# A change to a kernel

A Trainium2 kernel in raw Bass. Each change is traced through the code before it is run; then its result is given, and at the end why.

## The inputs

The reference program's inputs, by name, type and shape:

~~~text
x: float32 [1250, 768]
src: int32 [20000]
dst: int32 [20000]
edge_weight1: float32 [20000, 1]
L0_gnn_W_ah: float32 [768, 768]
L0_gnn_b_ah: float32 [768]
L0_gnn_W0: float32 [768, 768]
L0_gnn_a_src0: float32 [4, 192]
L0_gnn_a_dst0: float32 [4, 192]
L0_gnn_b0: float32 [768]
L0_gnn_W1: float32 [768, 768]
L0_gnn_a_src1: float32 [4, 192]
L0_gnn_a_dst1: float32 [4, 192]
L0_gnn_b1: float32 [768]
L0_gnn_W2: float32 [768, 768]
L0_gnn_a_src2: float32 [4, 192]
L0_gnn_a_dst2: float32 [4, 192]
L0_gnn_b2: float32 [768]
L0_gnn_W_out: float32 [2304, 768]
L0_gnn_b_out: float32 [768]
L0_mix_Wq: float32 [768, 768]
L0_mix_Wk: float32 [768, 768]
L0_mix_Wv: float32 [768, 768]
L0_mix_Wo: float32 [768, 768]
L0_mix_proj: float32 [256, 64]
L0_ffn_q_w: float32 [768, 768]
L0_ffn_q_b: float32 [768]
L0_ffn_k_w: float32 [768, 768]
L0_ffn_k_b: float32 [768]
L0_ffn_ao_w: float32 [768, 768]
L0_ffn_ao_b: float32 [768]
L0_ffn_recipe: float32 [96, 32]
L0_ffn_ctx_pat: float32 [96, 12]
L0_ffn_basis_emb: float32 [32, 768]
L0_ffn_basis_A: float32 [32, 768, 64]
L0_ffn_vout_w: float32 [64, 768]
L0_ffn_vout_b: float32 [768]
L0_ffn_up_w: float32 [768, 384]
L0_ffn_up_b: float32 [384]
L0_ffn_down_w: float32 [384, 768]
L0_ffn_down_b: float32 [768]
L0_ffn_n1_g: float32 [768]
L0_ffn_n1_b: float32 [768]
L0_ffn_n2_g: float32 [768]
L0_ffn_n2_b: float32 [768]
~~~

## The kernel

This version passes the check below. Parts that the changes do not touch are left out, as marked.

~~~python
from contextlib import ExitStack
import concourse.bass as bass
from concourse import mybir
F32 = mybir.dt.float32
# ... lines 5 to 10 stand in the diff
N, D = 1250, 768
T, NT = 125, 10
KT = D // 128
HALF = D // 2
# ... lines 15 to 17 left out
GH, GC, GL = 4, 192, 3
GI = GL * GH
MH, DH = 12, 64
MP = MH // 2
M = 256
NB, RANK, NN = 32, 64, 96
FF = 384
FJ = FF // 128
LN_EPS = 1e-5
MIX_EPS = 1e-4
NEG = -1e30
CHUNKS = [(0, 512), (512, 512), (1024, 226)]
# ... lines 30 to 32 left out
        self.eng, self.sem, self.n, self.i, self.per, self.start = eng, sem, 0, None, 0, 0
    def mark(self, ins):
        ins.then_inc(self.sem, 1)
        self.n += 1
    def settle(self):
        self.eng.wait_ge(self.sem, self.n if self.i is None else self.i * self.per + self.n)
    def step(self, ins):
        self.mark(ins)
        self.settle()
    def enter(self, i, per):
        self.i, self.per, self.start = i, per, self.n
    def leave(self, times):
        assert self.n - self.start == self.per, (self.n - self.start, self.per)
        self.n, self.i = self.start + self.per * times, None
# ... lines 47 to 50 left out
def node_view(x):
    return x.rearrange("(t p) d -> p t d", p=T)
def norm_stats(v, tally, src, stats, mv, veps):
    for t in range(NT):
        for c in range(2):
            tally.mark(v.bn_stats(stats[:, t, 6 * c:6 * c + 6], src[:, t, c * HALF:(c + 1) * HALF]))
    tally.settle()
    for t in range(NT):
        tally.mark(v.bn_aggr(mv[:, t, :], stats[:, t, :]))
    tally.settle()
    return v.tensor_scalar(veps[:, :], mv[:, :, 1], LN_EPS, None, ALU.add)
# ... lines 62 to 69 left out
        sb = lambda n, s, d=F32: ctx.enter_context(nc.sbuf_tensor(n, s, d))
        ps = lambda n, s: ctx.enter_context(nc.psum_tensor(n, s, F32))
        sem = g.sem
        x = sb("fr_x", [T, NT, D])
        wv = sb("fr_wv", [128, KT, D])
        stage = sb("fr_stage", [128, 2, KT, T])
        stats, mv = sb("fr_stats", [T, NT, 12]), sb("fr_mv", [T, NT, 2])
        veps, std, rstd = (sb(f"fr_{n}", [T, NT]) for n in ("veps", "std", "rstd"))
# ... lines 78 to 83 left out
        before = sb("fr_before", [T, T])
# ... lines 85 to 95 left out
        var_ok, std_ok, xn_ok = sem("fr_var"), sem("fr_std"), sem("fr_xn_ok")
        tr_ok, st_ok, xnT_ok, v_ok, v_out = (sem(f"fr_{n}") for n in ("tr_ok", "st_ok", "xnT_ok", "v_ok", "v_out"))
# ... lines 98 to 226 left out
        sb = lambda n, s, d=F32: ctx.enter_context(nc.sbuf_tensor("mx_" + n, s, d))
        ps = lambda n, s: ctx.enter_context(nc.psum_tensor("mx_" + n, s, F32))
        sem = lambda n: g.sem("mx_" + n)
# ... lines 230 to 233 left out
        halves = sb("halves", [128, 128])
        ones2 = sb("ones2", [2, T])
        kT, qT, sq = sb("kT", [128, N]), sb("qT", [128, N]), sb("sq", [128, N])
        dk, dq = sb("dk", [T, NT, 2]), sb("dq", [T, NT, 2])
        kf = sb("kf", [T, NT, 2 * M])
# ... lines 239 to 241 left out
        qf = sb("qf", [T, 3, 2 * M])
        qfT = sb("qfT", [128, 2, 4, T])
        mo = sb("mo", [T, NT, D])
        stage = sb("stage", [128, 2, KT, T])
# ... lines 246 to 251 left out
        kdd, kf_ok, kmax_ok, kmT, gd_ok, kmB, kb_ok = (sem(n) for n in ("kdd", "kf_ok", "kmax_ok", "kmT", "gd_ok", "kmB", "kb_ok"))
# ... lines 253 to 296 left out
                def linear(w):
                    for a, n in CHUNKS:
                        for k in range(KT):
                            ins = e.matmul(LQ[:, a:a + n], w[:, k], g.xnT[:, k, a:a + n], start=(k == 0), stop=(k == KT - 1))
                    return ins
# ... lines 302 to 478 left out
def lift(nc, g):
    with ExitStack() as ctx:
        sb = lambda n, s, d=F32: ctx.enter_context(nc.sbuf_tensor("li_" + n, s, d))
        ps = lambda n, s: ctx.enter_context(nc.psum_tensor("li_" + n, s, F32))
        sem = lambda n: g.sem("li_" + n)
# ... lines 484 to 491 left out
        rows = sb("rows", [2 * GI, N])
# ... lines 493 to 496 left out
        top, topd = sb("top", [T, 2, NT]), sb("topd", [T, NT, GI])
# ... lines 498 to 500 left out
        A, B, C = ps("A", [128, 3 * 512]), ps("B", [128, 3 * 512]), ps("C", [128, 2, 512])
# ... lines 502 to 507 left out
        b_in, rows_sent, uv_sent = sem("b_in"), sem("rows_sent"), sem("uv_sent")
# ... lines 509 to 693 left out
        sb = lambda n, s, d=F32: ctx.enter_context(nc.sbuf_tensor("gr_" + n, s, d))
        ps = lambda n, s: ctx.enter_context(nc.psum_tensor("gr_" + n, s, F32))
        sem = lambda n: g.sem("gr_" + n)
        tile = lambda t: slice(t * T, (t + 1) * T)
        cnt = sb("cnt", [T, NT, N])
        ub, vb = sb("ub", [T, 2, N]), sb("vb", [T, 2, N])
        h = sb("h", [T, 2, NT, HC])
        ring = sb("ring", [T, RING, N])
        bias = sb("bias", [T, GI * GC])
# ... lines 703 to 705 left out
        cnt_in, b_in = sem("cnt_in"), sem("b_in")
# ... lines 707 to 808 left out
def join(nc, g):
    KO = GL * KT
    with ExitStack() as ctx:
        sb = lambda n, s, d=F32: ctx.enter_context(nc.sbuf_tensor("jo_" + n, s, d))
        ps = lambda n, s: ctx.enter_context(nc.psum_tensor("jo_" + n, s, F32))
        sem = lambda n: g.sem("jo_" + n)
        w = sb("w", [128, KO, D])
        node = sb("node", [T, 2, GL * D])
        xt, mt = sb("xt", [T, 2, D]), sb("mt", [T, 2, D])
        bias = sb("bias", [T, D])
        stage = sb("stage", [128, 2, KO, T])
# ... lines 820 to 825 stand in the diff
            @block.sync
            def _(sp):
                def fetch(n, p):
                    rows = bass.ds(n * T, T)
                    sp.dma_start(node[:, p], g.node[rows, :]).then_inc(in_[p], 16)
                    sp.dma_start(xt[:, p], g.x[rows, :]).then_inc(in_[p], 16)
# ... lines 832 to 880 left out
            def _(e):
                e.wait_ge(b_in, 16)
                with e.Fori(0, NT // 2) as i:
                    for p in range(2):
                        n = i * 2 + p
                        e.wait_ge(in_[p], i * 48 + 48)
                        e.tensor_tensor(xt[:, p], xt[:, p], mt[:, p], ALU.add).then_inc(xm_ok, 1)
                        e.wait_ge(mm, n + 1)
                        e.wait_ge(x_ok, n)
                        e.tensor_tensor(tmp[:, p].rearrange("p (c n) -> p c n", c=2), O[0:T, p, :, 0:HALF],
                                        bias[:].rearrange("p (c n) -> p c n", c=2), ALU.add).then_inc(pre_ok, 1)
                        e.wait_ge(pre_ok, n + 1)
# ... lines 893 to 901 stand in the diff
        sem = lambda n: g.sem("ro_" + n)
        stats, mv, mv2 = sb("stats", [T, NT, 12]), sb("mv", [T, NT, 2]), sb("mv2", [T, NT, 2])
        veps, std, rstd, tmp = (sb(n, [T, NT]) for n in ("veps", "std", "rstd", "tmp"))
        gain, shift = sb("gain", [128, KT]), sb("shift", [128, KT])
        recipe, rmax, rsum, rrec = sb("recipe", [NN, NB]), sb("rmax", [NN, 1]), sb("rsum", [NN, 1]), sb("rrec", [NN, 1])
        pat, gate, gated = sb("pat", [NN, MH]), sb("gate", [NN, 1]), sb("gated", [NN, NN])
        ones = sb("ones", [NN, T])
        gateB = sb("gateB", [T, NN])
        bemb = sb("bemb", [NB, D])
        recT = sb("recT", [NB, NN])
        nemb = sb("nemb", [128, KT, NN])
        basis = sb("basis", [128, KT, NB, RANK])
        vw, vb = sb("vw", [RANK, D]), sb("vb", [T, D])
        z = sb("z", [T, 2, D])
        stage = sb("stage", [128, 2, KT, T])
        fin, rep, ex, sel = (sb(n, [T, NN]) for n in ("fin", "rep", "ex", "sel"))
        top, ntop, ssum, srec = sb("top", [T, 8]), sb("ntop", [T, 1]), sb("ssum", [T, 1]), sb("srec", [T, 1])
        selT = sb("selT", [NN, T])
        mixw = sb("mixw", [T, NB])
        pw = sb("pw", [T, NB, RANK])
        vs = sb("vs", [T, 128])
        vsT = sb("vsT", [RANK, T])
        TR, PR, S1, S2 = ps("TR", [128, 2, 512]), ps("PR", [128, NG, 512]), ps("S1", [128, 512]), ps("S2", [128, 512])
        gs_in, small_in, bas_in, vw_in = sem("gs_in"), sem("small_in"), sem("bas_in"), sem("vw_in")
        var_ok, std_ok, ones_ok, dve, act = sem("var_ok"), sem("std_ok"), sem("ones_ok"), sem("dve"), sem("act")
# ... lines 927 to 933 stand in the diff
        with nc.Block() as block:
            @block.sync
            def _(sp):
                sp.dma_start(recipe[:], g.ffn_recipe).then_inc(small_in, 16)
                sp.dma_start(pat[:], g.ffn_ctx_pat).then_inc(small_in, 16)
                sp.dma_start(bemb[:], g.ffn_basis_emb).then_inc(small_in, 16)
                for dst, v in ((gain, g.ffn_n1_g), (shift, g.ffn_n1_b)):
                    sp.dma_start(dst[:], v.rearrange("(k p) -> p k", p=128), allow_slow_non_contiguous=True).then_inc(gs_in, 16)
                for k in range(KT):
# ... lines 943 to 948 stand in the diff
                e.memset(g.v[:], 1.0).then_inc(ones_ok, 1)
# ... lines 950 to 957 stand in the diff
                e.wait_ge(small_in, 48)
                e.tensor_reduce(rmax[:], recipe[:], AX.X, ALU.max, negate=True).then_inc(rmax_ok, 1)
                seq.step(e.tensor_reduce(gate[:], pat[:], AX.X, ALU.add))
                e.tensor_scalar(gate[:], gate[:], -1.0 / N, None, ALU.mult).then_inc(pat_ok, 1)
                e.wait_ge(pexp_ok, 1)
                seq.step(e.tensor_scalar(gate[:], gate[:], 1.0, None, ALU.add))
# ... lines 964 to 966 left out
                seq.step(e.reciprocal(rrec[:], rsum[:]))
                e.tensor_scalar(recipe[:], recipe[:], rrec[:], None, ALU.mult).then_inc(rec_ok, 1)
                e.wait_ge(recT_mm, 1)
                e.tensor_copy(recT[:], S1[0:NB, 0:NN]).then_inc(recT_ok, 1)
                e.wait_ge(nemb_mm, 1)
                e.tensor_copy(nemb[:, 0:3], TR[:, 0, 0:3 * NN].rearrange("p (k n) -> p k n", k=3)).then_inc(setup, 1)
# ... lines 973 to 1008 stand in the diff
                        for c in range(NG):
                            e.wait_ge(pr_mm, n * NG + c + 1)
                            e.tensor_tensor(pw[:, c * NPB:(c + 1) * NPB], PR[0:T, c].rearrange("p (n r) -> p n r", r=RANK),
# ... lines 1012 to 1024 stand in the diff
                e.activation(recipe[:], recipe[:], ACT.Exp, bias=rmax[:], accum_out=rsum[:]).then_inc(rexp_ok, 1)
                e.wait_ge(pat_ok, 1)
                e.activation(gate[:], gate[:], ACT.Exp).then_inc(pexp_ok, 1)
                for i in range(2):
# ... lines 1029 to 1048 stand in the diff
                e.transpose(S1[0:NB, 0:NN], recipe[:], g.ident[0:NN, 0:NN]).then_inc(recT_mm, 1)
                e.wait_ge(recT_ok, 1)
                for k in range(KT):
                    ins = e.matmul(TR[:, k // 3, k % 3 * NN:(k % 3 + 1) * NN], bemb[:, k * 128:(k + 1) * 128], recT[:],
                                   start=True, stop=True)
                ins.then_inc(nemb_mm, 1)
                e.wait_ge(gd_ok, 1)
# ... lines 1056 to 1094 stand in the diff
        sb = lambda n, s, d=F32: ctx.enter_context(nc.sbuf_tensor("at_" + n, s, d))
        ps = lambda n, s: ctx.enter_context(nc.psum_tensor("at_" + n, s, F32))
# ... lines 1097 to 1110 stand in the diff
            with e.Fori(0, MP - 1) as m:
                pair(m, False)
            pair(MP - 1, True)
        with nc.Block() as block:
            @block.sync
            def _(sp):
                sp.dma_start(qw[:], weight_view(g.ffn_q_w)[:, :, 0:128]).then_inc(qw_in, 16)
                sp.dma_start(kw[:], weight_view(g.ffn_k_w)[:, :, 0:128]).then_inc(kw_in, 16)
# ... lines 1119 to 1143 stand in the diff
                    e.wait_ge(at_a, m * STEPS + u + 1)
                    e.wait_ge(ao_ok, m * STEPS + max(u - 1, 0))
                    for t in range(NT):
                        ins = e.matmul(O[0:T, u % 2, 0:W2], AT[:, u % 2, t * T:(t + 1) * T], g.v[:, t, bass.ds(m * W2, W2)],
# ... lines 1148 to 1222 stand in the diff
                        if u >= 0:
                            e.wait_ge(av_mm, m * STEPS + u + 1)
                            c = u // NT * (DH + 1)
                            e.reciprocal(rc[:, u % 2:u % 2 + 1], O[0:T, u % 2, c + DH:c + DH + 1]).then_inc(rc_ok, 1)
# ... lines 1227 to 1234 stand in the diff
        sb = lambda n, s, d=F32: ctx.enter_context(nc.sbuf_tensor("ta_" + n, s, d))
# ... lines 1236 to 1241 stand in the diff
        veps, std, rstd, tmp = (sb(n, [T, NT]) for n in ("veps", "std", "rstd", "tmp"))
        stage = sb("stage", [128, 2, KT, T])
# ... lines 1244 to 1249 stand in the diff
            sem(n) for n in ("tr_mm", "st_ok", "mm", "add_ok", "x2_ok", "dve", "var_ok", "std_ok"))
        z_ok, zt_mm, zs_ok, up_mm, u_ok, dn_mm, xt_ok, res_ok = (
            sem(n) for n in ("z_ok", "zt_mm", "zs_ok", "up_mm", "u_ok", "dn_mm", "xt_ok", "res_ok"))
        split = lambda x: x.rearrange("p (c n) -> p c n", c=2)
        with nc.Block() as block:
# ... lines 1255 to 1260 stand in the diff
                    sp.dma_start(dst[:], v.rearrange("(k p) -> p k", p=128), allow_slow_non_contiguous=True).then_inc(b_in, 16)
                sp.dma_start(wu[:], weight_view(g.ffn_up_w)).then_inc(w_in, 16)
                sp.dma_start(wd[:], weight_view(g.ffn_down_w)).then_inc(w_in, 16)
                for p in range(2):
                    sp.dma_start(xt[:, p], g.xj[p * T:(p + 1) * T, :]).then_inc(in_[p], 16)
                with sp.Fori(0, NT // 2 - 1) as i:
# ... lines 1267 to 1321 left out
            def _(e):
# ... lines 1323 to 1333 left out
                with e.Fori(0, NT // 2) as i:
                    for p in range(2):
                        n = i * 2 + p
                        e.wait_ge(zt_mm, n + 1)
                        for k in range(KT):
                            ins = e.activation(stage[:, p, k], TR[:, 0, k // 3, k % 3 * T:(k % 3 + 1) * T], ACT.Identity,
                                               bias=shift[:, k:k + 1], scale=gain[:, k:k + 1])
# ... lines 1341 to 1343 left out
                        for j in range(FJ):
                            ins = e.activation(uT[:, p, j], TR[:, 1, p, j * T:(j + 1) * T], ACT.Gelu, bias=bu[:, j:j + 1])
                        ins.then_inc(u_ok, 1)
            @block.vector
# ... lines 1348 to 1372 stand in the diff
                        e.wait_ge(xt_ok, 2 * n + 2)
                        e.wait_ge(sent[p], i * 16)
                        e.tensor_tensor(split(res[:, p]), O[0:T, p, :, 0:HALF], split(xt[:, p]), ALU.add).then_inc(res_ok, 1)
# ... lines 1376 to 1422 left out
):
# ... lines 1424 to 1470 left out
    scratch = lambda n, s: nc.dram_tensor(n, s, F32, kind="Internal").ap()
    g.table = scratch("edge_table", (CELLS + T, 1))
    g.mix_out = scratch("mixer_out", (N, D))
# ... lines 1474 to 1480 stand in the diff
        g.ident = keep(whole, "ident", [128, 128])
        with nc.cleanup_on_exit(), ExitStack() as gnn:
            g.table_sem, g.scattered = g.sem("table_zeroed"), g.sem("scattered")
            g.asad, g.as02 = keep(gnn, "asad", [T, NT, 2 * GI]), keep(gnn, "as02", [T, NT, GI])
            with ExitStack() as first:
                g.edge_add, g.edge_cell = keep(first, "edge_add", [T, EB]), keep(first, "edge_cell", [T, EB], I32)
                g.xnT = keep(first, "xnT", [128, KT, N])
                with ExitStack() as values:
                    g.v = keep(values, "mix_v", [T, NT, MH * (DH + 1)])
                    front(nc, g)
                    mix(nc, g, range(EB))
# ... lines 1492 to 1507 stand in the diff
    import concourse.bacc as _bacc
# ... lines 1509 to 1520 left out
~~~

## The check

Each version is built for the chip and then run in the instruction-level simulator with its race detector on. The run must end, and the outputs must be finite and agree with the reference within bounds. A version can fail by a data race, a semaphore race, a deadlock, NaN or inf, wrong values, a read of memory that it has not written, or a refusal by the build. The simulator fills memory that was never written with NaN and refuses most reads of bytes that still belong to an earlier tile. The race detector takes semaphore waits and drains, with what follows from them, as order. Queue order serves between TensorE's matmuls and transposes, except in the row-tile case below; on another engine it does not order a compute instruction's write after an earlier compute instruction's read, whatever the distance. It also counts as data races, when nothing orders them, two engines on one PSUM bank and 32-partition quadrant, reads included; two matmuls from different row tiles of one tiling mode into one bank and quadrant; and two Pool instructions in which different Q7 cores both read or both write the same 16 partitions, the cores being counted from each operand's start partition. A wait on an engine's compute instruction covers its earlier compute instructions. Most reads of SBUF or PSUM bytes last written under another tensor's name are refused, padding included.

## Change 1, to the kernel above

~~~diff
--- before.py
+++ after.py
@@ -5,6 +5,7 @@
 I32 = mybir.dt.int32
 U32 = mybir.dt.uint32
 BF16 = mybir.dt.bfloat16
+F32R = mybir.dt.float32r
 ALU = mybir.AluOpType
 ACT = mybir.ActivationFunctionType
 AX = mybir.AxisListType
@@ -820,6 +821,7 @@
         tmp = sb("tmp", [T, 2, D])
         TR, O = ps("TR", [128, 2, 2, 512]), ps("O", [128, 2, 2, 512])
         w_in, b_in = sem("w_in"), sem("b_in")
+        stats_ok = sem("stats_ok")
         in_, sent = [sem("in0"), sem("in1")], [sem("sent0"), sem("sent1")]
         tr_mm, st_ok, mm, xm_ok, pre_ok, x_ok = (sem(n) for n in ("tr_mm", "st_ok", "mm", "xm_ok", "pre_ok", "x_ok"))
         with nc.Block() as block:
@@ -893,9 +895,19 @@
                         e.wait_ge(xm_ok, n + 1)
                         e.scalar_tensor_tensor(out=g.y[:, n, :], in0=tmp[:, p], scalar=0.0, in1=xt[:, p],
                                                op0=ALU.max, op1=ALU.add).then_inc(x_ok, 1)
+                        e.wait_ge(x_ok, n + 1)
+                        for c in range(2):
+                            e.bn_stats(g.stats[:, bass.ds(n, 1), 6 * c:6 * c + 6].rearrange("p a s -> p (a s)"),
+                                       g.y[:, n, c * HALF:(c + 1) * HALF]).then_inc(stats_ok, 1)
+                e.wait_ge(stats_ok, 2 * NT)
 def route(nc, g):
     NG = 4
     NPB = NB // NG
+    def over_tiles(e, pair):
+        pair(0)
+        with e.Fori(1, NT // 2 - 1) as i:
+            pair(i)
+        pair(NT // 2 - 1)
     with ExitStack() as ctx:
         sb = lambda n, s, d=F32: ctx.enter_context(nc.sbuf_tensor("ro_" + n, s, d))
         ps = lambda n, s: ctx.enter_context(nc.psum_tensor("ro_" + n, s, F32))
@@ -927,7 +939,8 @@
         rmax_ok, rexp_ok, rec_ok, pat_ok, pexp_ok, gd_ok = (sem(n) for n in ("rmax_ok", "rexp_ok", "rec_ok", "pat_ok", "pexp_ok", "gd_ok"))
         recT_mm, recT_ok, nemb_mm, gateB_mm, setup = (sem(n) for n in ("recT_mm", "recT_ok", "nemb_mm", "gateB_mm", "setup"))
         z_ok, tr_mm, st_ok, nT_ok, sem_mm, pr_mm = (sem(n) for n in ("z_ok", "tr_mm", "st_ok", "nT_ok", "sem_mm", "pr_mm"))
-        fin_ok = sem("fin_ok")
+        top8_ok, rep_ok, sum_ok = sem("top8_ok"), sem("rep_ok"), sem("sum_ok")
+        fin_ok, y_ok, y_sent = sem("fin_ok"), sem("y_ok"), sem("y_sent")
         top_ok, ex_ok, sel_ok, selT_mm, selT_ok, mixw_mm, mixw_ok, pw_ok, vs_ok, vsT_mm, vsT_ok, v_mm, v_ok = (
             sem(n) for n in ("top_ok", "ex_ok", "sel_ok", "selT_mm", "selT_ok", "mixw_mm", "mixw_ok", "pw_ok", "vs_ok", "vsT_mm",
                              "vsT_ok", "v_mm", "v_ok"))
@@ -943,6 +956,9 @@
                     sp.dma_start(basis[:, k], g.ffn_basis_A[:, k * 128:(k + 1) * 128, :].rearrange("n p r -> p n r")).then_inc(bas_in, 16)
                 sp.dma_start(vw[:], g.ffn_vout_w).then_inc(vw_in, 16)
                 sp.dma_start(vb[:], g.ffn_vout_b.partition_broadcast(T)).then_inc(vw_in, 16)
+                sp.wait_ge(y_ok, NT)
+                sp.dma_start(node_view(g.y_dram), g.y[:]).then_inc(y_sent, 16)
+                sp.wait_ge(y_sent, 16)
             @block.gpsimd
             def _(e):
                 e.memset(ones[:], 1.0).then_inc(ones_ok, 1)
@@ -950,8 +966,12 @@
                 e.memset(vs[:], 0.0).then_inc(ones_ok, 1)
                 with e.Fori(0, NT // 2) as i:
                     for p in range(2):
-                        e.wait_ge(st_ok, (i * 2 + p + 1) * KT)
-                        e.tensor_copy(g.nT[:, :, bass.ds((i * 2 + p) * T, T)], stage[:, p]).then_inc(nT_ok, 1)
+                        n = i * 2 + p
+                        cols = bass.ds(n * T, T)
+                        e.wait_ge(st_ok, (n + 1) * KT)
+                        e.tensor_copy(g.nTh[:, :, cols], stage[:, p]).then_inc(nT_ok, 1)
+                        e.wait_ge(nT_ok, 2 * n + 1)
+                        e.tensor_tensor(g.nTl[:, :, cols], stage[:, p], g.nTh[:, :, cols].bitcast(F32), ALU.subtract).then_inc(nT_ok, 1)
             @block.vector
             def _(e):
                 seq = Tally(e, dve)
@@ -973,36 +993,55 @@
                 e.tensor_copy(nemb[:, 3:6], TR[:, 1, 0:3 * NN].rearrange("p (k n) -> p k n", k=3)).then_inc(setup, 1)
                 e.wait_ge(gateB_mm, 1)
                 e.tensor_copy(gateB[:], S2[0:T, 0:NN]).then_inc(setup, 1)
-                norm_stats(e, seq, g.y, stats, mv, veps).then_inc(var_ok, 1)
+                for t in range(NT):
+                    seq.mark(e.bn_aggr(mv[:, t, :], g.stats[:, t, :]))
+                seq.settle()
+                e.tensor_scalar(veps[:], mv[:, :, 1], LN_EPS, None, ALU.add).then_inc(var_ok, 1)
                 e.wait_ge(std_ok, 1)
                 newton_rstd(e, seq, rstd[:], std[:], veps[:], tmp[:])
                 for t in range(NT):
-                    seq.mark(e.tensor_scalar(g.y[:, t], g.y[:, t], mv[:, t, 0:1], rstd[:, t:t + 1], ALU.subtract, ALU.mult))
-                seq.settle()
+                    e.tensor_scalar(g.y[:, t], g.y[:, t], mv[:, t, 0:1], rstd[:, t:t + 1], ALU.subtract, ALU.mult).then_inc(y_ok, 1)
+                e.wait_ge(y_ok, NT)
                 norm_stats(e, seq, g.y, stats, mv2, veps).then_inc(var_ok, 1)
                 e.wait_ge(std_ok, 2)
                 newton_rstd(e, seq, rstd[:], std[:], veps[:], tmp[:])
+                def centre(n, p):
+                    e.tensor_scalar(z[:, p], g.y[:, n, :], mv2[:, n, 0:1], rstd[:, bass.ds(n, 1)],
+                                    ALU.subtract, ALU.mult).then_inc(z_ok, 1)
+                def add_bias(n):
+                    e.wait_ge(v_mm, n + 1)
+                    e.tensor_tensor(g.v[:, n, :].rearrange("p (c h d) -> p c h d", c=2, h=MP)[:, :, :, 0:DH],
+                                    TR[0:T, :, 0:HALF].rearrange("p c (h d) -> p c h d", h=MP),
+                                    vb[:].rearrange("p (c h d) -> p c h d", c=2, h=MP), ALU.add).then_inc(v_ok, 1)
+                centre(0, 0)
                 e.wait_ge(setup, 3)
                 e.wait_ge(vw_in, 32)
                 e.wait_ge(ones_ok, 3)
-                with e.Fori(0, NT // 2) as i:
-                    seq.enter(i, 12)
+                def pair(i):
                     for p in range(2):
                         n = i * 2 + p
-                        e.wait_ge(tr_mm, n)
-                        e.tensor_scalar(z[:, p], g.y[:, n, :], mv2[:, n, 0:1], rstd[:, bass.ds(n, 1)],
-                                        ALU.subtract, ALU.mult).then_inc(z_ok, 1)
+                        if not isinstance(n, int) or n + 1 < NT:
+                            if not isinstance(n, int) or n > 0:
+                                e.wait_ge(tr_mm, n)
+                            centre(n + 1, 1 - p)
                         e.wait_ge(sem_mm, n + 1)
-                        seq.step(e.tensor_tensor(fin[:], S1[0:T, 0:NN], gateB[:], ALU.mult))
+                        e.tensor_tensor(fin[:], S1[0:T, 0:NN], gateB[:], ALU.mult).then_inc(fin_ok, 1)
+                        e.wait_ge(fin_ok, 2 * n + 1)
                         e.sem_inc(fin_ok, 1)
-                        seq.step(e.max(top[:], fin[:]))
+                        e.max(top[:], fin[:]).then_inc(top8_ok, 1)
+                        e.wait_ge(top8_ok, n + 1)
                         e.tensor_scalar(ntop[:], top[:, 0:1], -1.0, None, ALU.mult).then_inc(top_ok, 1)
-                        seq.step(e.match_replace(rep[:], top[:], fin[:], NEG))
+                        e.match_replace(rep[:], top[:], fin[:], NEG).then_inc(rep_ok, 1)
                         e.wait_ge(ex_ok, n + 1)
-                        seq.step(e.scalar_tensor_tensor(out=sel[:], in0=rep[:], scalar=NEG, in1=ex[:], op0=ALU.is_equal,
-                                                        op1=ALU.mult, accum_out=ssum[:]))
-                        seq.step(e.reciprocal(srec[:], ssum[:]))
+                        e.wait_ge(rep_ok, n + 1)
+                        e.scalar_tensor_tensor(out=sel[:], in0=rep[:], scalar=NEG, in1=ex[:], op0=ALU.is_equal,
+                                               op1=ALU.mult, accum_out=ssum[:]).then_inc(sum_ok, 1)
+                        e.wait_ge(sum_ok, 2 * n + 1)
+                        e.reciprocal(srec[:], ssum[:]).then_inc(sum_ok, 1)
+                        e.wait_ge(sum_ok, 2 * n + 2)
                         e.tensor_scalar(sel[:], sel[:], srec[:], None, ALU.mult).then_inc(sel_ok, 1)
+                        if not isinstance(n, int) or n > 0:
+                            add_bias(n - 1)
                         e.wait_ge(mixw_mm, n + 1)
                         e.tensor_copy(mixw[:], S1[0:T, 128:128 + NB]).then_inc(mixw_ok, 1)
                         e.wait_ge(mixw_ok, n + 1)
@@ -1012,13 +1051,9 @@
                                             mixw[:, c * NPB:(c + 1) * NPB].unsqueeze(2).to_broadcast([T, NPB, RANK]),
                                             ALU.mult).then_inc(pw_ok, 1)
                         e.wait_ge(pw_ok, (n + 1) * NG)
-                        seq.step(e.tensor_reduce(vs[:, 0:RANK], pw[:].rearrange("p n r -> p r n"), AX.X, ALU.add))
-                        e.sem_inc(vs_ok, 1)
-                        e.wait_ge(v_mm, n + 1)
-                        e.tensor_tensor(g.v[:, n, :].rearrange("p (c h d) -> p c h d", c=2, h=MP)[:, :, :, 0:DH],
-                                        TR[0:T, :, 0:HALF].rearrange("p c (h d) -> p c h d", h=MP),
-                                        vb[:].rearrange("p (c h d) -> p c h d", c=2, h=MP), ALU.add).then_inc(v_ok, 1)
-                    seq.leave(NT // 2)
+                        e.tensor_reduce(vs[:, 0:RANK], pw[:].rearrange("p n r -> p r n"), AX.X, ALU.add).then_inc(vs_ok, 1)
+                over_tiles(e, pair)
+                add_bias(NT - 1)
             @block.scalar
             def _(e):
                 e.wait_ge(rmax_ok, 1)
@@ -1029,20 +1064,32 @@
                     e.wait_ge(var_ok, i + 1)
                     e.activation(std[:], veps[:], ACT.Sqrt).then_inc(std_ok, 1)
                 e.wait_ge(gs_in, 32)
-                with e.Fori(0, NT // 2) as i:
+                def pair(i):
                     for p in range(2):
                         n = i * 2 + p
-                        e.wait_ge(tr_mm, n + 1)
-                        e.wait_ge(nT_ok, n)
-                        for k in range(KT):
-                            e.activation(stage[:, p, k], TR[:, k // 3, k % 3 * T:(k % 3 + 1) * T], ACT.Identity,
-                                         bias=shift[:, k:k + 1], scale=gain[:, k:k + 1]).then_inc(st_ok, 1)
+                        if isinstance(n, int) and n == 0:
+                            affine(0, 0)
                         e.wait_ge(top_ok, n + 1)
                         e.activation(ex[:], fin[:], ACT.Exp, bias=ntop[:]).then_inc(ex_ok, 1)
+                        if not isinstance(n, int) or n > 0:
+                            turn_values(n - 1)
                         e.wait_ge(selT_mm, n + 1)
                         e.activation(selT[:], S2[0:NN, 0:T], ACT.Copy).then_inc(selT_ok, 1)
-                        e.wait_ge(vsT_mm, n + 1)
-                        e.activation(vsT[:], S2[0:RANK, 128:128 + T], ACT.Copy).then_inc(vsT_ok, 1)
+                        if not isinstance(n, int) or n + 1 < NT:
+                            affine(n + 1, 1 - p)
+                def affine(n, p):
+                    e.wait_ge(tr_mm, n + 1)
+                    if not isinstance(n, int) or n > 1:
+                        e.wait_ge(nT_ok, 2 * (n - 1))
+                        e.wait_ge(pr_mm, (n - 1) * NG)
+                    for k in range(KT):
+                        e.activation(stage[:, p, k], TR[:, k // 3, k % 3 * T:(k % 3 + 1) * T], ACT.Identity,
+                                     bias=shift[:, k:k + 1], scale=gain[:, k:k + 1]).then_inc(st_ok, 1)
+                def turn_values(n):
+                    e.wait_ge(vsT_mm, n + 1)
+                    e.activation(vsT[:], S2[0:RANK, 128:128 + T], ACT.Copy).then_inc(vsT_ok, 1)
+                over_tiles(e, pair)
+                turn_values(NT - 1)
             @block.tensor
             def _(e):
                 e.wait_ge(rec_ok, 1)
@@ -1056,39 +1103,66 @@
                 e.wait_ge(ones_ok, 3)
                 e.matmul(S2[0:T, 0:NN], ones[:], gated[:], start=True, stop=True).then_inc(gateB_mm, 1)
                 e.wait_ge(setup, 3)
-                e.wait_ge(bas_in, 16 * KT)
+                def turn(n, p):
+                    e.wait_ge(z_ok, n + 1)
+                    if not isinstance(n, int) or n > 1:
+                        e.wait_ge(v_ok, n - 1)
+                    for k in range(KT):
+                        ins = e.transpose(TR[:, k // 3, k % 3 * T:(k % 3 + 1) * T], z[:, p, k * 128:(k + 1) * 128],
+                                          g.ident[0:T, 0:T])
+                    ins.then_inc(tr_mm, 1)
+                def semantic(n, p):
+                    e.wait_ge(st_ok, (n + 1) * KT)
+                    if not isinstance(n, int) or n > 0:
+                        e.wait_ge(mixw_ok, n)
+                    for k in range(KT):
+                        ins = e.matmul(S1[0:T, 0:NN], stage[:, p, k], nemb[:, k], start=(k == 0), stop=(k == KT - 1))
+                    ins.then_inc(sem_mm, 1)
+                def turn_vs(n):
+                    e.wait_ge(vs_ok, n + 1)
+                    e.transpose(S2[:, 128:128 + T], vs[:], g.ident[0:T, 0:T]).then_inc(vsT_mm, 1)
+                def values(n):
+                    e.wait_ge(vsT_ok, n + 1)
+                    for c in range(2):
+                        ins = e.matmul(TR[0:T, c, 0:HALF], vsT[:], vw[:, c * HALF:(c + 1) * HALF], start=True, stop=True)
+                    ins.then_inc(v_mm, 1)
+                turn(0, 0)
+                semantic(0, 0)
                 e.wait_ge(vw_in, 32)
-                with e.Fori(0, NT // 2) as i:
+                def pair(i):
                     for p in range(2):
                         n = i * 2 + p
-                        e.wait_ge(z_ok, n + 1)
-                        e.wait_ge(v_ok, n)
-                        for k in range(KT):
-                            ins = e.transpose(TR[:, k // 3, k % 3 * T:(k % 3 + 1) * T], z[:, p, k * 128:(k + 1) * 128],
-                                              g.ident[0:T, 0:T])
-                        ins.then_inc(tr_mm, 1)
-                        e.wait_ge(st_ok, (n + 1) * KT)
-                        for k in range(KT):
-                            ins = e.matmul(S1[0:T, 0:NN], stage[:, p, k], nemb[:, k], start=(k == 0), stop=(k == KT - 1))
-                        ins.then_inc(sem_mm, 1)
                         for c in range(NG):
-                            e.wait_ge(pw_ok, n * NG)
+                            if isinstance(n, int) and n == 0:
+                                e.wait_ge(bas_in, 16 * KT)
+                            elif c == 0:
+                                e.wait_ge(pw_ok, n * NG)
                             for k in range(KT):
                                 ins = e.matmul(PR[0:T, c], stage[:, p, k], basis[:, k, c * NPB:(c + 1) * NPB].rearrange("p n r -> p (n r)"),
                                                start=(k == 0), stop=(k == KT - 1))
                             ins.then_inc(pr_mm, 1)
-                        e.wait_ge(sel_ok, n + 1)
-                        e.transpose(S2[0:NN, 0:T], sel[:], g.ident[0:T, 0:T]).then_inc(selT_mm, 1)
-                        e.wait_ge(selT_ok, n + 1)
-                        e.matmul(S1[0:T, 128:128 + NB], selT[:], recipe[:], start=True, stop=True).then_inc(mixw_mm, 1)
-                        e.wait_ge(vs_ok, n + 1)
-                        e.transpose(S2[:, 128:128 + T], vs[:], g.ident[0:T, 0:T]).then_inc(vsT_mm, 1)
-                        e.wait_ge(vsT_ok, n + 1)
-                        for c in range(2):
-                            ins = e.matmul(TR[0:T, c, 0:HALF], vsT[:], vw[:, c * HALF:(c + 1) * HALF], start=True, stop=True)
-                        ins.then_inc(v_mm, 1)
+                            before = not isinstance(n, int) or n > 0
+                            after = not isinstance(n, int) or n + 1 < NT
+                            if c == 0:
+                                if before:
+                                    turn_vs(n - 1)
+                                e.wait_ge(sel_ok, n + 1)
+                                e.transpose(S2[0:NN, 0:T], sel[:], g.ident[0:T, 0:T]).then_inc(selT_mm, 1)
+                            if c == 1:
+                                if before:
+                                    values(n - 1)
+                                e.wait_ge(selT_ok, n + 1)
+                                e.matmul(S1[0:T, 128:128 + NB], selT[:], recipe[:], start=True, stop=True).then_inc(mixw_mm, 1)
+                            if c == 2 and after:
+                                turn(n + 1, 1 - p)
+                            if c == 3 and after:
+                                semantic(n + 1, 1 - p)
+                over_tiles(e, pair)
+                turn_vs(NT - 1)
+                values(NT - 1)
 def attend(nc, g):
     STEPS = 2 * NT
+    CW, CS = 418, 416
     W2 = 2 * (DH + 1)
     NA = 500
     with ExitStack() as ctx:
@@ -1097,14 +1171,17 @@
         sem = lambda n: g.sem("at_" + n)
         qw, kw = sb("qw", [128, KT, 128]), sb("kw", [128, KT, 128])
         qb, kb = sb("qb", [128, KT]), sb("kb", [128, KT])
-        qz = sb("qz", [128, 2, N])
-        kT = sb("kT", [128, N])
+        wqh, wql, wkh, wkl = (sb(n, [128, KT, 128], F32R) for n in ("wqh", "wql", "wkh", "wkl"))
+        qf, kf = sb("qf", [128, N]), sb("kf", [128, N])
+        qq, kh, kl = sb("qq", [128, 2, N], F32R), sb("kh", [128, 2, N], F32R), sb("kl", [128, 2, N], F32R)
         nmax, rc = sb("nmax", [T, 2]), sb("rc", [T, 2])
         A = sb("A", [T, 2, N])
         AT = sb("AT", [T, 2, N])
-        S, O = ps("S", [128, 2, 3 * 512]), ps("O", [128, 2, 512])
-        b_in, qw_in, kw_in, zero = sem("b_in"), sem("qw_in"), sem("kw_in"), sem("zero")
-        q_mm, k_mm, q_out, k_out = sem("q_mm"), sem("k_mm"), sem("q_out"), sem("k_out")
+        S, O = ps("S", [128, 2, 3, 512]), ps("O", [128, 2, 512])
+        b_in, qw_in, kw_in, ws_ok = sem("b_in"), sem("qw_in"), sem("kw_in"), sem("ws_ok")
+        q_mm, k_mm, qf_ok, kf_ok, qb_ok = sem("q_mm"), sem("k_mm"), sem("qf_ok"), sem("kf_ok"), sem("qb_ok")
+        qs_ok, k0v_ok, k0a_ok, k1_ok = sem("qs_ok"), sem("k0v_ok"), sem("k0a_ok"), sem("k1_ok")
+        halves = [slice(0, DH), slice(DH, 128)]
         s_mm, max_ok, exp_ok, tt_mm, at_v, at_a, av_mm, rc_ok, ao_ok = (
             sem(n) for n in ("s_mm", "max_ok", "exp_ok", "tt_mm", "at_v", "at_a", "av_mm", "rc_ok", "ao_ok"))
         def over_pairs(e, pair):
@@ -1119,25 +1196,46 @@
                 for dst, v in ((qb, g.ffn_q_b), (kb, g.ffn_k_b)):
                     sp.dma_start(dst[:], v.rearrange("(k p) -> p k", p=128), allow_slow_non_contiguous=True).then_inc(b_in, 16)
                 with sp.Fori(1, MP) as m:
-                    sp.wait_ge(q_mm, m)
+                    sp.wait_ge(ws_ok, m * 4)
                     sp.dma_start(qw[:], weight_view(g.ffn_q_w)[:, :, bass.ds(m * 128, 128)]).then_inc(qw_in, 16)
-                    sp.wait_ge(k_mm, m)
                     sp.dma_start(kw[:], weight_view(g.ffn_k_w)[:, :, bass.ds(m * 128, 128)]).then_inc(kw_in, 16)
             @block.gpsimd
             def _(e):
-                e.memset(qz[DH:128, 0, :], 0.0).then_inc(zero, 1)
-                e.memset(qz[0:DH, 1, :], 0.0).then_inc(zero, 1)
+                def weights(m):
+                    for w, into, high, low, used in ((qw, qw_in, wqh, wql, q_mm), (kw, kw_in, wkh, wkl, k_mm)):
+                        e.wait_ge(into, m * 16 + 16)
+                        e.wait_ge(used, m)
+                        e.tensor_copy(high[:], w[:]).then_inc(ws_ok, 1)
+                        e.wait_ge(ws_ok, m * 4 + (1 if w is qw else 3))
+                        e.tensor_tensor(low[:], w[:], high[:].bitcast(F32), ALU.subtract).then_inc(ws_ok, 1)
+                def pair(m, last):
+                    e.wait_ge(kf_ok, m + 1)
+                    e.tensor_copy(kh[halves[1], 1], kf[halves[1]]).then_inc(k1_ok, 1)
+                    e.wait_ge(k1_ok, m * 4 + 1)
+                    e.tensor_tensor(kl[halves[1], 1], kf[halves[1]], kh[halves[1], 1].bitcast(F32), ALU.subtract).then_inc(k1_ok, 1)
+                    e.tensor_tensor(kl[halves[0], 1], kf[halves[1]], kh[halves[1], 1].bitcast(F32), ALU.subtract).then_inc(k1_ok, 1)
+                    e.tensor_copy(kh[halves[0], 1], kf[halves[1]]).then_inc(k1_ok, 1)
+                    if not last:
+                        weights(m + 1)
+                weights(0)
+                over_pairs(e, pair)
             @block.tensor
             def _(e):
-                def linear(w, slot):
-                    for a, n in CHUNKS:
+                def linear(high, low, slot):
+                    for b in range(3):
                         for k in range(KT):
-                            ins = e.matmul(S[:, slot, a:a + n], w[:, k], g.nT[:, k, a:a + n], start=(k == 0), stop=(k == KT - 1))
+                            cols = slice(b * CS, b * CS + CW)
+                            for w, x in ((high, g.nTh), (high, g.nTl), (low, g.nTh)):
+                                ins = e.matmul(S[:, slot, b, 0:CW], w[:, k], x[:, k, cols], start=(k == 0 and w is high and x is g.nTh),
+                                               stop=(k == KT - 1 and w is low))
                     return ins
                 def scores(u):
-                    for a, n in CHUNKS:
-                        ins = e.matmul(S[0:T, u % 2, a:a + n], qz[:, u // NT, u % NT * T:(u % NT + 1) * T], kT[:, a:a + n],
-                                       start=True, stop=True)
+                    h = u // NT
+                    q = qq[:, h, u % NT * T:(u % NT + 1) * T]
+                    for b in range(3):
+                        cols = slice(b * CS, b * CS + CW)
+                        e.matmul(S[0:T, u % 2, b, 0:CW], q, kh[:, h, cols], start=True, stop=False)
+                        ins = e.matmul(S[0:T, u % 2, b, 0:CW], q, kl[:, h, cols], start=False, stop=True)
                     ins.then_inc(s_mm, 1)
                 def values(m, u):
                     e.wait_ge(at_v, m * STEPS + u + 1)
@@ -1148,75 +1246,96 @@
                                        start=(t == 0), stop=(t == NT - 1))
                     ins.then_inc(av_mm, 1)
                 def pair(m, last):
-                    e.wait_ge(q_out, 2 * m + 2)
-                    e.wait_ge(k_out, m + 1)
+                    e.wait_ge(qs_ok, 4 * m + 4)
+                    e.wait_ge(k0v_ok, 3 * m + 3)
+                    e.wait_ge(k0a_ok, m + 1)
                     scores(0)
                     scores(1)
                     for u in range(STEPS):
                         e.wait_ge(exp_ok, m * STEPS + u + 1)
                         for t in range(NT):
-                            a = t // 4 * 512 + t % 4 * T
-                            ins = e.transpose(S[0:T, u % 2, a:a + T], A[:, u % 2, t * T:(t + 1) * T], g.ident[0:T, 0:T])
+                            ins = e.transpose(S[0:T, u % 2, t // 4, t % 4 * T:(t % 4 + 1) * T], A[:, u % 2, t * T:(t + 1) * T], g.ident[0:T, 0:T])
                         ins.then_inc(tt_mm, 1)
                         if u > 0:
                             values(m, u - 1)
                         if not last or u + 2 < STEPS:
                             e.wait_ge(at_v, m * STEPS + u + 1)
                             e.wait_ge(at_a, m * STEPS + u + 1)
+                        if u + 2 == NT:
+                            e.wait_ge(k1_ok, 4 * m + 4)
                         if u + 2 < STEPS:
                             scores(u + 2)
                         elif not last:
-                            w, into, done = ((qw, qw_in, q_mm), (kw, kw_in, k_mm))[u + 2 - STEPS]
-                            e.wait_ge(into, (m + 2) * 16)
-                            linear(w, u % 2).then_inc(done, 1)
+                            high, low, done, c = ((wqh, wql, q_mm, 2), (wkh, wkl, k_mm, 4))[u + 2 - STEPS]
+                            e.wait_ge(ws_ok, 4 * (m + 1) + c)
+                            linear(high, low, u % 2).then_inc(done, 1)
                     values(m, STEPS - 1)
-                e.wait_ge(zero, 2)
-                e.wait_ge(qw_in, 16)
-                linear(qw, 0).then_inc(q_mm, 1)
-                e.wait_ge(kw_in, 16)
-                linear(kw, 1).then_inc(k_mm, 1)
+                e.wait_ge(ws_ok, 2)
+                linear(wqh, wql, 0).then_inc(q_mm, 1)
+                e.wait_ge(ws_ok, 4)
+                linear(wkh, wkl, 1).then_inc(k_mm, 1)
                 over_pairs(e, pair)
             @block.scalar
             def _(e):
+                def wide(out, slot, rows, fn, **kw):
+                    e.activation(out[:, 0:3 * CS].rearrange("p (b n) -> p b n", b=3), S[rows, slot, :, 0:CS], fn, **kw)
+                    return e.activation(out[:, 3 * CS:N], S[rows, slot, 2, CS:CW], fn, **kw)
+                def queries(m):
+                    e.wait_ge(q_mm, m + 1)
+                    e.wait_ge(qs_ok, 4 * m)
+                    wide(qf, 0, slice(0, 128), ACT.Identity, bias=qb[:, bass.ds(m, 1)], scale=DH ** -0.5).then_inc(qf_ok, 1)
                 def keys(m):
                     e.wait_ge(k_mm, m + 1)
-                    e.activation(kT[:], S[:, 1, 0:N], ACT.Identity, bias=kb[:, bass.ds(m, 1)]).then_inc(k_out, 1)
+                    e.wait_ge(k1_ok, 4 * m)
+                    wide(kf, 1, slice(0, 128), ACT.Identity, bias=kb[:, bass.ds(m, 1)]).then_inc(kf_ok, 1)
+                    e.wait_ge(kf_ok, m + 1)
+                    e.activation(kh[halves[1], 0], kf[halves[0]], ACT.Copy).then_inc(k0a_ok, 1)
                 def pair(m, last):
                     for s in range(STEPS + 1):
                         u = s - 1
                         if u >= 0:
                             e.wait_ge(tt_mm, m * STEPS + u + 1)
                             e.wait_ge(av_mm, m * STEPS + max(u - 1, 0))
-                            e.activation(AT[:, u % 2, 0:NA], S[0:T, u % 2, 0:NA], ACT.Copy)
-                            e.activation(AT[:, u % 2, 2 * NA:N], S[0:T, u % 2, 1024:1024 + N - 2 * NA], ACT.Copy).then_inc(at_a, 1)
+                            e.activation(AT[:, u % 2, 0:NA], S[0:T, u % 2, 0, 0:NA], ACT.Copy)
+                            e.activation(AT[:, u % 2, 2 * NA:N], S[0:T, u % 2, 2, 0:N - 2 * NA], ACT.Copy).then_inc(at_a, 1)
                         if s < STEPS:
                             e.wait_ge(max_ok, m * STEPS + s + 1)
                             e.wait_ge(tt_mm, m * STEPS + max(s - 1, 0))
-                            e.activation(A[:, s % 2], S[0:T, s % 2, 0:N], ACT.Exp, bias=nmax[:, s % 2:s % 2 + 1]).then_inc(exp_ok, 1)
+                            wide(A[:, s % 2], s % 2, slice(0, T), ACT.Exp, bias=nmax[:, s % 2:s % 2 + 1]).then_inc(exp_ok, 1)
+                        if s == STEPS - 1 and not last:
+                            queries(m + 1)
                     if not last:
                         keys(m + 1)
-                e.wait_ge(b_in, 32)
+                e.wait_ge(qb_ok, 1)
+                queries(0)
                 keys(0)
                 over_pairs(e, pair)
             @block.vector
             def _(e):
                 def queries(m):
-                    e.wait_ge(q_mm, m + 1)
+                    e.wait_ge(qf_ok, m + 1)
                     for h in range(2):
-                        rows = slice(h * DH, (h + 1) * DH)
-                        e.tensor_scalar(qz[rows, h, :], S[rows, 0, 0:N], qb[rows, bass.ds(m, 1)], DH ** -0.5,
-                                        ALU.add, ALU.mult).then_inc(q_out, 1)
+                        e.tensor_copy(qq[halves[h], h], qf[halves[h]]).then_inc(qs_ok, 1)
+                    e.wait_ge(qs_ok, 4 * m + 2)
+                    for h in range(2):
+                        e.tensor_tensor(qq[halves[1 - h], h], qf[halves[h]], qq[halves[h], h].bitcast(F32), ALU.subtract).then_inc(qs_ok, 1)
+                def keys(m):
+                    e.wait_ge(kf_ok, m + 1)
+                    e.tensor_copy(kh[halves[0], 0], kf[halves[0]]).then_inc(k0v_ok, 1)
+                    e.wait_ge(k0v_ok, 3 * m + 1)
+                    for h in range(2):
+                        e.tensor_tensor(kl[halves[h], 0], kf[halves[0]], kh[halves[0], 0].bitcast(F32), ALU.subtract).then_inc(k0v_ok, 1)
                 def pair(m, last):
                     for s in range(STEPS + 2):
                         if s < STEPS:
                             e.wait_ge(s_mm, m * STEPS + s + 1)
-                            e.tensor_reduce(nmax[:, s % 2:s % 2 + 1], S[0:T, s % 2, 0:N], AX.X, ALU.max,
+                            e.tensor_reduce(nmax[:, s % 2:s % 2 + 1], S[0:T, s % 2, :, 0:CW], AX.XY, ALU.max,
                                             negate=True).then_inc(max_ok, 1)
                         u = s - 1
                         if 0 <= u < STEPS:
                             e.wait_ge(tt_mm, m * STEPS + u + 1)
                             e.wait_ge(av_mm, m * STEPS + max(u - 1, 0))
-                            e.tensor_copy(AT[:, u % 2, NA:2 * NA], S[0:T, u % 2, 512:512 + NA]).then_inc(at_v, 1)
+                            e.tensor_copy(AT[:, u % 2, NA:2 * NA], S[0:T, u % 2, 1, 0:NA]).then_inc(at_v, 1)
                         if s == STEPS and not last:
                             queries(m + 1)
                         u = s - 2
@@ -1227,8 +1346,12 @@
                             e.wait_ge(rc_ok, m * STEPS + u + 1)
                             e.tensor_scalar(g.ao[:, u % NT, bass.ds(m * 128 + u // NT * DH, DH)], O[0:T, u % 2, c:c + DH],
                                             rc[:, u % 2:u % 2 + 1], None, ALU.mult).then_inc(ao_ok, 1)
+                    if not last:
+                        keys(m + 1)
                 e.wait_ge(b_in, 32)
+                e.tensor_scalar(qb[:], qb[:], DH ** -0.5, None, ALU.mult).then_inc(qb_ok, 1)
                 queries(0)
+                keys(0)
                 over_pairs(e, pair)
 def tail(nc, g):
     with ExitStack() as ctx:
@@ -1236,6 +1359,7 @@
         ps = lambda n, s: ctx.enter_context(nc.psum_tensor("ta_" + n, s, F32))
         sem = lambda n: g.sem("ta_" + n)
         wo, wu, wd = sb("wo", [128, KT, D]), sb("wu", [128, KT, FF]), sb("wd", [128, FJ, D])
+        x2 = sb("x2", [T, NT, D])
         bo, bd = sb("bo", [T, D]), sb("bd", [T, D])
         gain, shift, bu = sb("gain", [128, KT]), sb("shift", [128, KT]), sb("bu", [128, FJ])
         stats, mv = sb("stats", [T, NT, 12]), sb("mv", [T, NT, 2])
@@ -1244,6 +1368,7 @@
         z, xt, res = sb("z", [T, 2, D]), sb("xt", [T, 2, D]), sb("res", [T, 2, D])
         uT = sb("uT", [128, 2, FJ, T])
         TR, O = ps("TR", [128, 2, 2, 512]), ps("O", [128, 2, 2, 512])
+        y_in = [sem("y_in0"), sem("y_in1")]
         wo_in, w_in, b_in = sem("wo_in"), sem("w_in"), sem("b_in")
         in_, sent = [sem("in0"), sem("in1")], [sem("sent0"), sem("sent1")]
         tr_mm, st_ok, mm, add_ok, x2_ok, dve, var_ok, std_ok = (
@@ -1255,6 +1380,9 @@
             @block.sync
             def _(sp):
                 sp.dma_start(wo[:], weight_view(g.ffn_ao_w)).then_inc(wo_in, 16)
+                for c in range(2):
+                    ts = slice(c * NT // 2, (c + 1) * NT // 2)
+                    sp.dma_start(x2[:, ts], node_view(g.y_dram)[:, ts]).then_inc(y_in[c], 16)
                 sp.dma_start(bo[:], g.ffn_ao_b.partition_broadcast(T)).then_inc(b_in, 16)
                 sp.dma_start(bd[:], g.ffn_down_b.partition_broadcast(T)).then_inc(b_in, 16)
                 for dst, v in ((gain, g.ffn_n2_g), (shift, g.ffn_n2_b), (bu, g.ffn_up_b)):
@@ -1348,25 +1476,27 @@
             def _(e):
                 seq = Tally(e, dve)
                 e.wait_ge(b_in, 80)
+                for y in y_in:
+                    e.wait_ge(y, 16)
                 with e.Fori(0, NT // 2) as i:
                     for p in range(2):
                         n = i * 2 + p
                         e.wait_ge(mm, n + 1)
                         e.tensor_tensor(split(z[:, p]), O[0:T, p, :, 0:HALF], split(bo[:]), ALU.add).then_inc(add_ok, 1)
                         e.wait_ge(add_ok, n + 1)
-                        e.tensor_tensor(g.y[:, n, :], g.y[:, n, :], z[:, p], ALU.add).then_inc(x2_ok, 1)
+                        e.tensor_tensor(x2[:, n, :], x2[:, n, :], z[:, p], ALU.add).then_inc(x2_ok, 1)
                 e.wait_ge(x2_ok, NT)
-                norm_stats(e, seq, g.y, stats, mv, veps).then_inc(var_ok, 1)
+                norm_stats(e, seq, x2, stats, mv, veps).then_inc(var_ok, 1)
                 e.wait_ge(std_ok, 1)
                 newton_rstd(e, seq, rstd[:], std[:], veps[:], tmp[:])
                 with e.Fori(0, NT // 2) as i:
                     for p in range(2):
                         n = i * 2 + p
                         e.wait_ge(zt_mm, n)
-                        e.tensor_scalar(z[:, p], g.y[:, n, :], mv[:, n, 0:1], rstd[:, bass.ds(n, 1)],
+                        e.tensor_scalar(z[:, p], x2[:, n, :], mv[:, n, 0:1], rstd[:, bass.ds(n, 1)],
                                         ALU.subtract, ALU.mult).then_inc(z_ok, 1)
                         e.wait_ge(in_[p], i * 16 + 16)
-                        e.tensor_tensor(xt[:, p], xt[:, p], g.y[:, n, :], ALU.add).then_inc(xt_ok, 1)
+                        e.tensor_tensor(xt[:, p], xt[:, p], x2[:, n, :], ALU.add).then_inc(xt_ok, 1)
                         e.wait_ge(xt_ok, 2 * n + 1)
                         e.tensor_tensor(xt[:, p], xt[:, p], bd[:], ALU.add).then_inc(xt_ok, 1)
                         e.wait_ge(dn_mm, n + 1)
@@ -1474,7 +1604,7 @@
     g.rows, g.uv = scratch("score_rows", (2 * GI, N)), scratch("score_uv", (2 * GI, N))
     g.h = scratch("gnn_h", (GI, N, GC))
     g.node = scratch("gnn_nodes", (N, GL * D))
-    g.xj = scratch("residual", (N, D))
+    g.xj, g.y_dram = scratch("residual", (N, D)), scratch("normed_residual", (N, D))
     g.sem = lambda n: nc.alloc_semaphore(name=n)
     keep = lambda scope, n, s, d=F32: scope.enter_context(nc.sbuf_tensor(n, s, d))
     with ExitStack() as whole:
@@ -1492,16 +1622,15 @@
                 lift(nc, g)
             graph(nc, g)
         with nc.cleanup_on_exit(), ExitStack() as ffn:
-            g.y = keep(ffn, "y", [T, NT, D])
+            g.y = g.ao = keep(ffn, "y", [T, NT, D])
+            g.stats = keep(ffn, "stats", [T, NT, 12])
             join(nc, g)
-            with ExitStack() as late:
-                g.ao = keep(late, "ao", [T, NT, D])
-                with ExitStack() as attention:
-                    g.v = keep(attention, "ffn_v", [T, NT, MH * (DH + 1)])
-                    g.nT = keep(attention, "normedT", [128, KT, N])
-                    route(nc, g)
-                    attend(nc, g)
-                tail(nc, g)
+            with ExitStack() as attention:
+                g.v = keep(attention, "ffn_v", [T, NT, MH * (DH + 1)])
+                g.nTh, g.nTl = keep(attention, "normed_high", [128, KT, N], F32R), keep(attention, "normed_low", [128, KT, N], F32R)
+                route(nc, g)
+                attend(nc, g)
+            tail(nc, g)
 _INS = ['x', 'src', 'dst', 'L0_gnn_W_ah', 'L0_gnn_b_ah', 'L0_gnn_W0', 'L0_gnn_a_src0', 'L0_gnn_a_dst0', 'L0_gnn_b0', 'L0_gnn_W1', 'L0_gnn_a_src1', 'L0_gnn_a_dst1', 'L0_gnn_b1', 'L0_gnn_W2', 'L0_gnn_a_src2', 'L0_gnn_a_dst2', 'L0_gnn_b2', 'L0_gnn_W_out', 'L0_gnn_b_out', 'L0_mix_Wq', 'L0_mix_Wk', 'L0_mix_Wv', 'L0_mix_Wo', 'L0_mix_proj', 'L0_ffn_q_w', 'L0_ffn_q_b', 'L0_ffn_k_w', 'L0_ffn_k_b', 'L0_ffn_ao_w', 'L0_ffn_ao_b', 'L0_ffn_recipe', 'L0_ffn_ctx_pat', 'L0_ffn_basis_emb', 'L0_ffn_basis_A', 'L0_ffn_vout_w', 'L0_ffn_vout_b', 'L0_ffn_up_w', 'L0_ffn_up_b', 'L0_ffn_down_w', 'L0_ffn_down_b', 'L0_ffn_n1_g', 'L0_ffn_n1_b', 'L0_ffn_n2_g', 'L0_ffn_n2_b']
 def kernel(**inputs):
     import numpy as _np
~~~

### Trace

1. Hunks in order.
- `F32R` is added.
- join: `stats_ok` is added, with two `bn_stats` per tile into `g.stats`.
- route: `over_tiles` peels the first and last pair of tiles. `top8_ok, rep_ok, sum_ok, y_ok, y_sent` are added. sync stores `g.y` to `g.y_dram`. Pool writes `g.nTh`, `g.nTl`. DVE, ACT and PE are software-pipelined over TR, PR, S1 and S2.
- attend: float32r splits of weights, queries and keys; S is reshaped to `[128, 2, 3, 512]` with columns of 418 and step 416.
- tail: `x2` is loaded from `g.y_dram`.
- driver: `g.ao` aliases `g.y`, and `g.stats`, `g.nTh`, `g.nTl` are kept.

2. join. `bn_stats` of tile n reads `g.y[:, n]` after `wait_ge(x_ok, n + 1)`. The increments are 2 per tile, 20 in all, and `e.wait_ge(stats_ok, 2 * NT)` asks for 20. The output is `[T, 6]` at columns 0 and 6, so all 12 are filled for every tile before route's `bn_aggr` reads them.

3. Is there space in route? Bytes per partition now: ident 512, y 30720, stats 480, v 31200, nTh and nTl 60000, which is 122912. Before: 512 + 61440 + 31200 + 30000 = 123152. Route's own SBUF list gains no tensor, and comes to about 86920, so the total is near 209832 of about 212,800 and 240 below the version that fitted. PSUM is 2 + 4 + 1 + 1 = 8 banks in route and 6 + 2 = 8 in attend.

4. The store of y. `y_ok` gets 10 increments; sync waits for 10, starts the DMA, and waits `y_sent` 16. Nothing in route writes `g.y` afterwards. attend writes the alias `g.ao` in a later Block, and tail reads `g.y_dram` after the bytes landed. `x2` is loaded in two halves of 5 tiles, each with its own semaphore, and DVE waits for both. The alias closes.

5. DVE counts in route. `fin_ok`: tile 0 goes to 1, is waited at 1, then `sem_inc` gives 2; tile 1 waits 3; tile 9 waits 19. `sum_ok` is waited at 2n+1 and 2n+2. z: `centre(n + 1, 1 - p)` overwrites the slot that `turn(n-1)` read, and `wait_ge(tr_mm, n)` covers that; slot 1 at n = 0 has no reader yet. `pw` at tile n+1 is rewritten after `mixw_mm` n+2, which PE issues after `turn_vs(n)` had waited `vs_ok` n+1, so the reduce has read it. These hold.

6. Can route deadlock? At tile 1 PE does PR bank 0, `turn_vs(0)` (needs `vs_ok` 1, given at the end of DVE tile 0), then waits `sel_ok` 2. DVE needs `sem_mm` 2, given at PE tile 0 c == 3, and `ex_ok` 2 from ACT, which needs only `top_ok` 2. PE `values(0)` needs `vsT_ok` 1 from ACT's `turn_values(0)`, whose `vsT_mm` 1 is already given. DVE `add_bias(0)` then gets `v_mm` 1, and PE `turn(2)` gets `v_ok` 1. No cycle appears; the tail calls `turn_vs(9)` and `values(9)` match `turn_values(9)` and `add_bias(9)`.

7. Bank TR. `turn(n+1)` at c == 2 waits `v_ok` n, so `add_bias(n-1)` has finished reading TR. ACT `affine(n+1)` reads TR after `tr_mm` n+2. PE's next TR write is `values(n)` in tile n+1, c == 1; before it PE issued `semantic(n+1)`, which waited `st_ok` (n+2)*6. Ordered.

8. Bank S1. `semantic(n+1)` waits `mixw_ok` n+1, which covers DVE's read of columns 128:160 at tile n and its earlier `fin` read. The mixw matmul at tile n follows `sel_ok` n+1, which comes after DVE's read of S1 into `fin`. Ordered.

9. Bank S2 has three accesses per tile. PE writes `S2[:, 128:128 + T]` (`turn_vs`), PE writes `S2[0:NN, 0:T]` (selT), and ACT reads both regions. Question: is ACT's vsT read ordered with the selT transpose that now follows `turn_vs`?
PE, tile 1, c == 0: `turn_vs(0)` issues its transpose, `vsT_mm` becomes 1; then `e.wait_ge(sel_ok, n + 1)` with 2; then `e.transpose(S2[0:NN, 0:T], sel[:], ...)`.
ACT, tile 1: `wait_ge(top_ok, 2)`, Exp with `ex_ok` 2, then `turn_values(0)`: `wait_ge(vsT_mm, 1)` and `e.activation(vsT[:], S2[0:RANK, 128:128 + T], ACT.Copy).then_inc(vsT_ok, 1)`.

10. What does `sel_ok` 2 bring with it? DVE's sel at tile 1 waited `ex_ok` 2. That increment belongs to the Exp, issued before the vsT read, so it covers ACT only up to the Exp. DVE's other waits so far are `sem_mm`, `rep_ok` and `sum_ok`, none of them after the vsT read. `add_bias(0)`, which would carry it through `v_mm`, stands after sel. PE's own wait on `vsT_ok` is in `values(n - 1)`, at c == 1, one step later. In the other direction, ACT's read waits only `vsT_mm` 1, given before the selT write. Neither precedes the other.

11. Do they share a quadrant? ACT reads partitions 0-63 of bank S2; the transpose writes partitions 0-95. Quadrants 0 and 1 are shared. The columns differ (0:125 against 128:253), but the Trainium skill's PSUM page states that disjoint columns of one bank and quadrant still collide between engines. The pair recurs in the loop, for example n = 5: `vsT_mm` 5, `sel_ok` 6, `vsT_ok` 5 not yet waited; and at n = 9. Tile 0 is free of it, since `before` is false. The removed order was `e.wait_ge(vsT_ok, n + 1)` ahead of the next tile's selT.

12. Remaining places, briefly. `stage` reuse: `affine(n+1)` waits `nT_ok` 2n and `pr_mm` 4n, so Pool's two reads and PE's reads of tile n-1 are over. Pool's subtract reads `nTh` after `nT_ok` 2n+1. PR: `pw_ok` n*4 is waited at c == 0 and serves all four banks.

13. attend: column windows 0, 416, 832 with width 418 end at 1250, inside a 512-column bank. `wide` copies 3*416 = 1248 plus the last 2. `tensor_reduce` over XY sees duplicate columns, harmless for a maximum. The second key half is waited before `scores(10)` by `k1_ok` 4m+4. Weight counts 4(m+1)+2 and +4 match the two halves of `weights`. Both SBUF inputs of each subtract start in the same quadrant, and all matmul operands are float32r written by casting instructions, with even widths. No build refusal shows in printed lines.

14. Weighing. The build looks likely to go through and the counts complete. The S2 pair in steps 9 to 11 has no ordering path on any schedule from tile 1 on, and it is met in route, before attend. The forecast is a data race on PSUM bank S2 between the selT transpose and ACT's vsT read.

Verdict before the run: it fails with a data race (chance of passing: 7 in 100).

### Result

The version failed with a data race.

~~~text
PsumBankConflict: PSUM bank conflict (core 0): Activation READ(ro_S2) and the earlier PE WRITE(ro_S2) both use PSUM bank 7, partitions 0-31, and nothing orders them: the earlier instruction is PE instruction #4002 and engine Activation is only synchronized with PE instructions through #4001.
Prior Instruction I-5810 :  PE Matmult wait:S[ro_sel_ok]>=2 out=[dt.float32@ro_S2_set:[[512, 96], [1, 125]]] in=[dt.float32@ident_set:[[128, 125], [1, 125]], dt.float32@ro_sel_set:[[96, 125], [1, 96]]] start_tensor_calc=True stop_tensor_calc=True is_transpose=True tile_size=(128, 128) tile_position=(0, 0)  update:S[ro_selT_mm]++1
Current Instruction I-5635 : ACT Activation wait:S[ro_vsT_mm]>=1 out=[dt.float32@ro_vsT_set:[[125, 64], [1, 125]]] in=[dt.float32@ro_S2_set+128:[[512, 64], [1, 125]], 0, 1, 0] func=ActivationFunctionType.Copy  update:S[ro_vsT_ok]++1
~~~

## Trying a fix

Steps 9 to 11 found it: PE #4002, I-5810, is the selT transpose at `ro_sel_ok` 2; ACT I-5635 is the vsT read, in bank 7. PE needs `vsT_ok` n first. The same slip stands in attend: Pool's `weights(m + 1)` follows offset-64 `k1_ok` work unordered.

~~~diff
--- before.py
+++ after.py
@@ -1147,4 +1147,5 @@
                                 if before:
                                     turn_vs(n - 1)
+                                    e.wait_ge(vsT_ok, n)
                                 e.wait_ge(sel_ok, n + 1)
                                 e.transpose(S2[0:NN, 0:T], sel[:], g.ident[0:T, 0:T]).then_inc(selT_mm, 1)
@@ -1217,4 +1218,5 @@
                     e.tensor_copy(kh[halves[0], 1], kf[halves[1]]).then_inc(k1_ok, 1)
                     if not last:
+                        e.wait_ge(k1_ok, m * 4 + 4)
                         weights(m + 1)
                 weights(0)
~~~

ACT gives `vsT_ok` n after `vsT_mm` n and before it waits for selT, so the new PE wait closes the S2 race without a cycle. In attend, cores 0 to 3 serve partitions 64 to 127 for the second key half, but cores 4 to 7 serve them for the weights; `k1_ok` 4m+4 orders the two. Both waits reuse existing counts and take no space. The risk left is a fault in attend or tail that the early stop hid, or the float32r accuracy. Chance of passing: 80 in 100.

The patched version passed the check.

The pass confirms that the `vsT_ok` wait ahead of selT closes the S2 conflict; the patched version was not run on a chip. The patch cures the fault. The `vsT_ok` wait gives up the overlap of the selT transpose with ACT's vsT copy, an overlap that bank S2 forbids. The attend fault is not the same slip: it lies between two Pool instructions whose Q7 cores differ on partitions 64 to 127, which the check's text counts as a data race. The `k1_ok` wait ahead of `weights(m + 1)` orders them. That hazard follows from the printed code and the check's text; no run tested the wait alone.

## Why change 1 failed

The rule comes from the check's text: two engines on one PSUM bank and quadrant need an order, reads included, whatever the columns.

The base kernel supplied it: PE waited `vsT_ok` for tile n before its v matmuls, hence before the next tile's selT.

On a chip the run would go wrong when the two overlap in time: as the Trainium skill's PSUM page has it, they raise `PSUM_COLLISION` and can corrupt the read. How often they do was not measured.

The trace in hindsight. The forecast was right; steps 9 to 11 decide it.
Step 9: "three accesses per tile" is false; it then lists two PE writes and two ACT reads, four.
Step 10: "DVE's other waits so far are `sem_mm`, `rep_ok` and `sum_ok`" is false; `fin_ok`, `top8_ok`, `tr_mm`, `mixw_mm`, `mixw_ok`, `pr_mm` and `pw_ok` are waited too. None carries the tile 0 vsT read, so the finding stands.
Step 13: "all matmul operands are float32r" is false: attend's `AT` and `g.v` are F32. "With even widths" is false for `q`, 125 columns; 418 is even.
The trace also missed the Pool pair in attend: the printed waits leave the later `k1_ok` work unordered with `weights(m + 1)`.
The first result settles that the build accepts the change; the patched version passed the whole check.

To carry over. When software pipelining moves one engine's access to a PSUM bank and quadrant ahead of the wait on another engine's access to them, trace which instruction each remaining semaphore value covers, even if the columns are disjoint.
